# A change to a kernel

A Trainium2 kernel in raw Bass. Each change is traced through the code before it is run; then its result is given, and at the end why.

## The inputs

The reference program's inputs, by name, type and shape:

~~~text
x: float32 [6250, 128]
src: int32 [100000]
dst: int32 [100000]
edge_attr_16: float32 [100000, 16]
edge_attr_64: float32 [100000, 64]
edge_type_16: int32 [100000]
edge_weight: float32 [100000]
node_vec: float32 [6250]
L0_gnn_W_rel: float32 [3, 16, 128, 128]
L0_gnn_b_rel: float32 [3, 128]
L0_gnn_W_loop: float32 [3, 128, 128]
L0_gnn_W_gat: float32 [3, 128, 128]
L0_gnn_attn_l: float32 [3, 4, 32]
L0_gnn_attn_r: float32 [3, 4, 32]
L0_gnn_b_gat: float32 [3, 128]
L0_gnn_W_fuse: float32 [256, 128]
L0_gnn_b_fuse: float32 [128]
L0_gnn_W_gate: float32 [129, 128]
L0_gnn_b_gate: float32 [128]
L1_gnn_W1: float32 [128, 128]
L1_gnn_b1: float32 [128]
L1_gnn_g1: float32 [128]
L1_gnn_bt1: float32 [128]
L1_gnn_We1: float32 [256, 128]
L1_gnn_be1: float32 [128]
L1_gnn_We2: float32 [128, 1]
L1_gnn_be2: float32 [1]
L1_gnn_Wn1: float32 [128, 128]
L1_gnn_bn1: float32 [128]
L1_gnn_Wn2: float32 [128, 1]
L1_gnn_bn2: float32 [1]
L1_gnn_Wg: float32 [256, 128]
L1_gnn_bg: float32 [128]
L1_gnn_g2: float32 [128]
L1_gnn_bt2: float32 [128]
L2_gnn_W_lin: float32 [128, 128]
L2_gnn_W_edge: float32 [128, 16]
L2_gnn_att_src: float32 [1, 4, 32]
L2_gnn_att_dst: float32 [1, 4, 32]
L2_gnn_att_edge: float32 [1, 4, 32]
L2_gnn_bias: float32 [128]
L2_gnn_ln_gamma: float32 [128]
L2_gnn_ln_beta: float32 [128]
L3_gnn_Wt: float32 [1, 64]
L3_gnn_bt: float32 [64]
L3_gnn_Wq1: float32 [128, 128]
L3_gnn_bq1: float32 [128]
L3_gnn_Wk1: float32 [128, 128]
L3_gnn_bk1: float32 [128]
L3_gnn_Wv1: float32 [128, 128]
L3_gnn_bv1: float32 [128]
L3_gnn_We1: float32 [128, 128]
L3_gnn_Wskip1: float32 [128, 128]
L3_gnn_bskip1: float32 [128]
L3_gnn_Wq2: float32 [128, 128]
L3_gnn_bq2: float32 [128]
L3_gnn_Wk2: float32 [128, 128]
L3_gnn_bk2: float32 [128]
L3_gnn_Wv2: float32 [128, 128]
L3_gnn_bv2: float32 [128]
L3_gnn_We2: float32 [128, 128]
L3_gnn_Wskip2: float32 [128, 128]
L3_gnn_bskip2: float32 [128]
~~~

## The kernel

This version passes the check below. Parts that the changes do not touch are left out, as marked.

~~~python
from contextlib import ExitStack
import concourse.bass as bass
from concourse import mybir
F32 = mybir.dt.float32
BF16 = mybir.dt.bfloat16
I32 = mybir.dt.int32
U32 = mybir.dt.uint32
ALU = mybir.AluOpType
ACT = mybir.ActivationFunctionType
AX = mybir.AxisListType.X
P = 128
NODES, EDGES, D = 6250, 100000, 128
# ... lines 13 to 23 left out
GPS = 4
ST = GPS * GT
NGROUPS = (EDGES + NBINS * (GE - 1)) // GE
NSUPER = -(-NGROUPS // GPS)
# ... lines 28 to 34 left out
RING = 4
# ... lines 36 to 43 left out
class Chain:
    def __init__(self, engine, sem, start=0):
        self.engine, self.sem, self.start, self.n = engine, sem, start, 0
    def link(self, ins):
        ins.then_inc(self.sem, 1)
        self.n += 1
        self.engine.wait_ge(self.sem, self.start + self.n)
    def later(self, ins):
        ins.then_inc(self.sem, 1)
        self.n += 1
    def mark(self, ins):
        ins.then_inc(self.sem, 1)
        self.n += 1
        return self.n
    def until(self, mark):
        self.engine.wait_ge(self.sem, self.start + mark)
    def catch_up(self):
        if self.n:
            self.engine.wait_ge(self.sem, self.start + self.n)
    def end(self, per):
        assert self.n == per, self.n
def hold(engine, sem, value):
    if not isinstance(value, int) or value > 0:
        engine.wait_ge(sem, value)
def park(engine):
    engine.nop(nofuse=True)
# ... lines 70 to 98 left out
    def buffer(self, name, shape=(P, NB, D), dt=F32):
        return self.stack.enter_context(self.g.nc.sbuf_tensor(f"{self.name}_{name}", list(shape), dt))
    def gathers_before(self, slots=RING):
        before = list(self.g.seen)
# ... lines 103 to 105 left out
    def semaphore(self, name):
        self.used.append(self.stack.enter_context(self.g.nc.semaphore(f"{self.name}_{name}")))
        return self.used[-1]
# ... lines 109 to 111 left out
        ins = pe.transpose(g.bank[0][:, j * D:(j + 1) * D], src[:, j, :], g.ident[:, :])
# ... lines 113 to 158 left out
    rel = layer is not None
# ... lines 160 to 171 left out
        loaded, wflip, wkept = p.semaphore("weights_in"), p.semaphore("weight_flipped"), p.semaphore("weight_kept")
        tile_ready, flipped, kept = p.semaphore("tile_ready"), p.semaphore("flipped"), p.semaphore("kept")
        z_made, z_kept, rows_ready = p.semaphore("z_made"), p.semaphore("z_kept"), p.semaphore("rows_ready")
        dst_kept, rows_out, chain = p.semaphore("dst_kept"), p.semaphore("rows_out"), p.semaphore("chain")
        loop_made, loop_kept, score_in = p.semaphore("loop_made"), p.semaphore("loop_kept"), p.semaphore("score_in")
        rel_made, even_kept, odd_kept = p.semaphore("rel_made"), p.semaphore("even_kept"), p.semaphore("odd_kept")
# ... lines 178 to 323 left out
        rel, gat, hc = p.buffer("rel"), p.buffer("gat"), p.buffer("hc")
        relT, gatT, denom = p.buffer("relT"), p.buffer("gatT"), p.buffer("denom", (P, NB, HEADS))
        stat, square = p.buffer("stat", (P, 4, NB)), p.buffer("square")
        loaded, tile_ready, flipped, kept = (p.semaphore("weights_in"), p.semaphore("tile_ready"), p.semaphore("flipped"),
                                             p.semaphore("kept"))
        made, gate_in, gate_made, chain = (p.semaphore("product_made"), p.semaphore("gate_in"), p.semaphore("gate_made"),
                                           p.semaphore("chain"))
# ... lines 331 to 370 left out
                def step(t):
                    hold(act, made, M * t)
                    keep_flipped(act, g, relT, flipped, F * t + 1, kept)
                    keep_flipped(act, g, gatT, flipped, F * t + 2, kept)
                    if gated:
                        act.wait_ge(made, M * t + 1)
                        keep_flipped(act, g, relT, flipped, F * t + 3, kept)
                        act.wait_ge(gate_in, t + 1)
                        act.activation(flat(gat), flat(rel), ACT.Sigmoid).then_inc(gate_made, 1)
                    if last:
                        deviation(act, stat, variance_ready, t + 1, deviation_ready)
# ... lines 382 to 424 left out
        loaded, nv_zero, tile_ready, flipped, kept = (p.semaphore("weights_in"), p.semaphore("node_vec_cleared"),
                                                      p.semaphore("tile_ready"), p.semaphore("flipped"), p.semaphore("kept"))
        made, bank_read, rows_ready, rows_out, chain = (p.semaphore("product_made"), p.semaphore("product_read"),
                                                        p.semaphore("rows_ready"), p.semaphore("rows_out"),
                                                        p.semaphore("chain"))
# ... lines 430 to 445 left out
                def step(t):
                    sp.wait_ge(rows_ready, t + 1)
                    park(sp)
                    sp.wait_ge(a_kept, t + 1)
                    park(sp)
                    sp.dma_start(tab[:, bins_of(t), :], row[:, :, :]).then_inc(rows_out, 16)
# ... lines 452 to 456 left out
                def step(t):
                    hold(pe, kept, 2 * t)
                    flip(pe, g, cur, tile_ready, t + 1, flipped)
                    pe.wait_ge(kept, 2 * t + 1)
                    hold(pe, bank_read, 2 * t)
                    product(pe, g, 1, [(curT, w1[:, :])], made)
                    flip(pe, g, hc, h_ready, t + 1, flipped)
                    pe.wait_ge(kept, 2 * t + 2)
                    hold(pe, a_kept, t)
                    product(pe, g, 2, [(curT, we1[:, 0, :])], made)
                    product(pe, g, 3, [(curT, we1[:, 1, :])], made)
# ... lines 468 to 470 left out
                def step(t):
                    hold(act, made, 3 * t)
                    keep_flipped(act, g, curT, flipped, 2 * t + 1, kept)
                    deviation(act, stat, variance_ready, t + 1, deviation_ready)
                    act.wait_ge(made, 3 * t + 1)
                    keep_flipped(act, g, curT, flipped, 2 * t + 2, kept)
                    act.wait_ge(made, 3 * t + 2)
                    hold(act, rows_out, 16 * t)
                    act.activation(row[:, :, D:2 * D], bank_tiles(g, 2), ACT.Copy).then_inc(a_kept, 1)
# ... lines 480 to 517 left out
        gin, gate, square, stat = p.buffer("gin"), p.buffer("gate"), p.buffer("square"), p.buffer("stat", (P, 4, NB))
        loaded, tile_ready, flipped, kept = (p.semaphore("weights_in"), p.semaphore("tile_ready"), p.semaphore("flipped"),
                                             p.semaphore("kept"))
        made, gate_in, gate_made, chain = (p.semaphore("product_made"), p.semaphore("gate_in"), p.semaphore("gate_made"),
                                           p.semaphore("chain"))
# ... lines 523 to 533 left out
                def step(t):
                    hold(pe, kept, 2 * t)
                    flip(pe, g, hc, tile_ready, 2 * t + 1, flipped)
                    pe.wait_ge(kept, 2 * t + 1)
                    flip(pe, g, ag, tile_ready, 2 * t + 2, flipped)
                    pe.wait_ge(kept, 2 * t + 2)
                    hold(pe, gate_in, t)
                    product(pe, g, 1, [(hT, wg[:, 0, :]), (aT, wg[:, 1, :])], made)
# ... lines 542 to 544 left out
                def step(t):
                    hold(act, made, t)
                    keep_flipped(act, g, hT, flipped, 2 * t + 1, kept)
                    keep_flipped(act, g, aT, flipped, 2 * t + 2, kept)
                    act.wait_ge(gate_in, t + 1)
                    act.activation(flat(gate), flat(gin), ACT.Sigmoid).then_inc(gate_made, 1)
                    deviation(act, stat, variance_ready, 2 * t + 1, deviation_ready)
                    deviation(act, stat, variance_ready, 2 * t + 2, deviation_ready)
# ... lines 553 to 583 left out
        loaded, low_ready, low_made, chain = (p.semaphore("weights_in"), p.semaphore("low_ready"), p.semaphore("low_made"),
                                              p.semaphore("chain"))
# ... lines 586 to 594 left out
                def step(t):
                    deviation(act, stat, variance_ready, 2 * t + 1, deviation_ready)
                    act.wait_ge(low_ready, t + 1)
                    act.activation(flat(low), flat(low), ACT.Exp).then_inc(low_made, 1)
                    deviation(act, stat, variance_ready, 2 * t + 2, deviation_ready)
# ... lines 600 to 621 left out
def conv_sources(g, k, inp):
    a, nc = g.a, g.nc
    with Pass(g, f"source3{k}") as p:
# ... lines 625 to 628 left out
        loaded, tile_ready, flipped, kept = (p.semaphore("weights_in"), p.semaphore("tile_ready"), p.semaphore("flipped"),
                                             p.semaphore("kept"))
        made, taken, rows_ready, rows_out, chain = (p.semaphore("product_made"), p.semaphore("products_taken"),
                                                    p.semaphore("rows_ready"), p.semaphore("rows_out"), p.semaphore("chain"))
# ... lines 633 to 639 left out
                def step(t):
                    sp.wait_ge(rows_ready, t + 1)
                    park(sp)
                    sp.dma_start(tab[:, bins_of(t), :], row[:, :, :]).then_inc(rows_out, 16)
# ... lines 644 to 648 left out
                def step(t):
                    hold(pe, taken, t)
                    flip(pe, g, cur, tile_ready, t + 1, flipped)
                    pe.wait_ge(kept, t + 1)
                    for bank, n in ((1, "k"), (2, "v"), (3, "q"), (0, "skip")):
                        product(pe, g, bank, [(curT, w[n][:, :])], made)
# ... lines 655 to 657 left out
                def step(t):
                    hold(act, made, 4 * t)
                    keep_flipped(act, g, curT, flipped, t + 1, kept)
# ... lines 661 to 687 left out
def conv_close(g, last):
    nc = g.nc
    with Pass(g, f"close3{int(last)}") as p:
        y, square, stat = p.buffer("y"), p.buffer("square"), p.buffer("stat", (P, 4, NB))
        denom = p.buffer("denom", (P, NB, HEADS))
        chain, variance_ready, deviation_ready = (p.semaphore("chain"), p.semaphore("variance_ready"),
                                                  p.semaphore("deviation_ready"))
        written = p.semaphore("result_written")
        PER = ATTENDED_LINKS + (3 + NORM_LINKS if last else 1)
        with nc.Block() as block:
            if last:
# ... lines 699 to 702 left out
                def _(sp):
                    sp.wait_ge(chain, NSTEPS * PER)
                    full = (NBINS - 1) * P
                    sp.dma_start(g.out[0:full, :].rearrange("(b p) c -> p b c", p=P), g.x[:, 0:NBINS - 1, :]
                                 ).then_inc(written, 16)
                    sp.dma_start(g.out[full:NODES, :], g.x[0:LAST, NBINS - 1, :]).then_inc(written, 16)
                    sp.wait_ge(written, 32)
            @block.vector
            def _(v):
                def step(t):
                    d = Chain(v, chain, t * PER)
                    attended(v, d, g, t, y, denom)
                    skip = g.acc[:, bins_of(t), 0:D]
                    if last:
                        d.link(v.tensor_tensor(y[:, :, :], y[:, :, :], skip, ALU.add))
                        d.link(v.tensor_tensor(y[:, :, :], y[:, :, :], g.x[:, bins_of(t), :], ALU.add))
                        normalise(v, d, y, square, stat, variance_ready, deviation_ready, t + 1)
                        d.link(v.tensor_scalar(g.x[:, bins_of(t), :], y[:, :, :], 1.0, None, ALU.mult))
                    else:
                        d.link(v.tensor_tensor(g.h[:, bins_of(t), :], y[:, :, :], skip, ALU.add))
                    d.end(PER)
                steps(v, NSTEPS, step)
def superblocks(engine, step):
    def full(q, s):
        n, m = s + 2, s + 1
        step((q + n // RING, n % RING), (q + m // RING, m % RING), (q, s))
    step((0, 0), None, None)
    step((0, 1), (0, 0), None)
    for q in range((NSUPER - 2) // RING):
        for s in range(RING):
            full(q, s)
# ... lines 734 to 750 stand in the diff
    return (qs[0] + (qs[1] + 1) // RING, (qs[1] + 1) % RING)
def tiles_of(u):
    return bass.ds(u * ST, ST)
def load_bins(engine, g, u, first=0, count=GPS):
    at = g.bin_row[0:1, u * GPS + first:u * GPS + first + count]
    _, bins = g.nc.values_load_multi_w_load_instructions(
        at, engines=(engine.engine,), min_val=0, max_val=NBINS - 1,
        skip_runtime_bounds_check_because="the chip bounds every bin number by the last bin where it is made")
    return list(bins)
def make_onehot(v, g, u, onehot, onehot_made, place1=None):
    place1 = g.place1[:, :] if place1 is None else place1
    v.tensor_tensor(onehot[:, :, :], place1.unsqueeze(1).to_broadcast([P, ST, P]),
                    g.places[:, tiles_of(u)].unsqueeze(2).to_broadcast([P, ST, P]), ALU.is_equal
                    ).then_inc(onehot_made, 1)
def gather_rows(pool, g, table, index, ring, rows, ring_kept, sums_made, gathered):
    R, TURN, HALF = len(rows), 4 * RING, 2 * RING
    def fetch(q, half):
        turn, wide = q * 2 + half, HALF * ST
        if isinstance(turn, int):
            wide = min(wide, NTILES - turn * wide)
        pool.tensor_copy(ring[:, half * HALF * ST:half * HALF * ST + wide],
                         index[:, bass.ds(turn * (HALF * ST), wide)]).then_inc(ring_kept, 1)
        pool.wait_ge(ring_kept, turn + 1)
    def one(q, s):
        u = q * TURN + s
        hold(pool, sums_made, GPS * (u - R + 1))
# ... lines 777 to 779 left out
        for j in range(ST):
            pool.indirect_dma_start(out=rows[s % R][:, j, :], out_offset=None, in_=table,
                                    in_offset=bass.IndirectOffsetOnAxis(ap=ring[:, s * ST + j:s * ST + j + 1], axis=0)
                                    ).then_inc(gathered[s % R], 16)
# ... lines 784 to 790 left out
def attention_edges(g, name, table, index, scored_edges=False, conv=None):
    a, nc = g.a, g.nc
    Z = 0 if scored_edges else D
    W = Z + ZW
    A0 = 0 if conv is None and not scored_edges else Z
    ACC0 = D - Z + A0
    with Pass(g, name) as p:
        spare = g.h[:, :, :].rearrange("p b c -> p (b c)")
        rows = [spare[:, s * ST * W:(s + 1) * ST * W].rearrange("p (t c) -> p t c", c=W) for s in range(RING - 1)]
        rows.append(p.buffer("rows3", (P, ST, W))[:, :, :])
        ring = p.buffer("ring", (P, 4 * RING * ST), U32)
        onehot = [p.buffer(f"onehot{s}", (P, ST, P)) for s in range(RING)]
        if conv is None:
            flippedT = [p.buffer(f"onehotT{s}", (P, ST, P), BF16) for s in range(2)]
            narrow = p.buffer("narrow_onehot", (P, ST, P), BF16)
            narrow_made = p.semaphore("narrow_made")
        else:
            room = g.edge_score[:, :, :].rearrange("p t h -> p (t h)")
            flippedT = [p.buffer("onehotT0", (P, ST, P))[:, :, :],
                        room[:, 2 * ST * P:3 * ST * P].rearrange("p (t c) -> p t c", c=P)]
        score = [p.buffer(f"score{s}", (P, ST, HEADS)) for s in range(2)]
        arg, spread = p.buffer("arg", (P, ST, HEADS)), p.buffer("spread", (P, ST, HEADS))
# ... lines 813 to 817 left out
        gathered, seen = g.gathered, p.gathers_before()
        (ring_kept, onehot_made, onehot_flipped, flipped_kept, dst_spread, score_made, score_turned, rising_made, top_made,
         fall_made, top_turned, arg_made, weight_made, weight_kept, rate_made, factor_made, sums_scaled, rows_weighted, sums_made, sums_taken,
         chain, cleared) = (p.semaphore(n) for n in (
# ... lines 822 to 825 left out
        if conv is not None:
            w_e = p.buffer("w_e", (P, D))
            feat = room[:, 0:2 * ST * P].rearrange("p (s c) -> p s c", s=2)
            feat_in = [p.semaphore(f"feat_in{s}") for s in range(2)]
            w_in, half_ready, half_taken = p.semaphore("w_in"), p.semaphore("half_ready"), p.semaphore("half_taken")
        flip_b = g.bank[0]
        narrow_b, dst_b = flip_b[:, 0:512].bitcast(BF16), flip_b[:, 512:512 + 3 * ST * HEADS]
# ... lines 833 to 836 left out
        sum_b = [g.bank[2][:, 512:512 + W - A0], g.bank[3][:, 512:512 + W - A0], g.bank[3][:, 0:W - A0]]
# ... lines 838 to 841 left out
        with nc.Block() as block:
# ... lines 843 to 846 left out
            def _(sp):
                if conv is not None:
                    sp.dma_start(w_e[:, :], a[f"L3_gnn_We{conv}"]).then_inc(w_in, 16)
                def load(q, s):
                    u = q * 2 + s
                    if conv is not None:
                        hold(sp, half_ready, 2 * (u - 1))
                        park(sp)
                        sp.dma_start(feat[:, s, :], g.edge_feat[:, bass.ds(u * (ST * P), ST * P)]
                                     ).then_inc(feat_in[s], 16)
                    hold(sp, top_made, u - 1)
                    park(sp)
                    sp.dma_start(fresh[s][:, :], g.fresh_d[bass.ds(u * SLOTS_SB, SLOTS_SB + 1)].partition_broadcast(HEADS)
                                 ).then_inc(fresh_in[s], 16)
# ... lines 861 to 864 left out
            def _(pe):
                if conv is not None:
                    pe.wait_ge(w_in, 16)
                def flip_onehot(n):
# ... lines 869 to 874 left out
                    else:
                        pe.wait_ge(onehot_made, u + 1)
# ... lines 877 to 879 left out
                    ins.then_inc(onehot_flipped, 1)
                def spread_dst(n, bins):
                    u, s = number(n), n[1] % 2
                    pe.wait_ge(flipped_kept, u + 1)
# ... lines 884 to 888 left out
                    ins.then_inc(dst_spread, 1)
                def spread_half(n, half, bins):
                    u, s = number(n), n[1] % 2
                    if half == 0:
                        pe.wait_ge(flipped_kept, u + 1)
# ... lines 894 to 921 left out
                def sum_group(o, k):
# ... lines 923 to 1009 left out
                def onehot_ahead(n):
                    hold(v, sums_made, GPS * (number(n) - RING + 1))
                    make_onehot(v, g, number(n), onehot[n[1]], onehot_made, place_b if conv is None else None)
# ... lines 1013 to 1130 left out
        at = [i - d for d in range(depth)]
# ... lines 1132 to 1134 left out
def conv_edges(g, name, conv):
    a, nc = g.a, g.nc
    W = D + ZW
    with Pass(g, name) as p:
        spare = g.h[:, :, :].rearrange("p b c -> p (b c)")
        rows = [spare[:, s * ST * W:(s + 1) * ST * W].rearrange("p (t c) -> p t c", c=W) for s in range(RING - 1)]
        rows.append(p.buffer("rows3", (P, ST, W))[:, :, :])
        ring = p.buffer("ring", (P, 4 * RING * ST), U32)
        onehot = [p.buffer(f"onehot{s}", (P, ST * P)) for s in range(2)]
        room = g.edge_score[:, :, :].rearrange("p t h -> p (t h)")
        feat = [room[:, s * ST * P:(s + 1) * ST * P] for s in range(2)]
        onehotT = [p.buffer("onehotT0", (P, ST * P))[:, :], room[:, 2 * ST * P:3 * ST * P]]
# ... lines 1147 to 1157 left out
        gathered, seen = g.gathered, p.gathers_before()
# ... lines 1159 to 1175 left out
        sum_b = [g.bank[3][:, at:at + ZW] for at in (0, 256, 512, 768)]
# ... lines 1177 to 1180 left out
        with nc.Block() as block:
# ... lines 1182 to 1205 left out
                def step(p, n, m):
                    if p:
                        load_features(p)
                    if n:
                        load_marks(n)
                    if m:
                        load_onehot(m)
                stages(sp, step, 3)
            @block.tensor
            def _(pe):
# ... lines 1216 to 1258 left out
                def sum_group(o, k):
# ... lines 1260 to 1293 left out
            def _(act):
# ... lines 1295 to 1303 left out
                def step(p, n, m):
# ... lines 1305 to 1312 left out
                    act.activation(factor[s % 2][:, :], rate[s % 2][:, :], ACT.Identity,
                                   bias=g.cold[:, bass.ds(u, 1)], scale=g.hot[:, bass.ds(u, 1)]).then_inc(factor_made, 1)
# ... lines 1315 to 1322 left out
            def _(v):
# ... lines 1324 to 1335 left out
                def link(m):
                    u, s = number(m), m[1] % 2
                    v.wait_ge(line_made, u + 1)
                    v.tensor_tensor_scan(linked[:, 0:RUNS], line[s][:, 0:RUNS], line_b[:, 0:RUNS], -BIG, ALU.add, ALU.max)
                    v.tensor_tensor_scan(linked[:, LINE - 1:RUNS - 1:-1], line[s][:, :RUNS - 1:-1], line_b[:, :RUNS - 1:-1],
                                         -BIG, ALU.add, ALU.max).then_inc(linked_made, 1)
# ... lines 1342 to 1350 left out
                def convolve_half(n, half):
                    u, s = number(n), n[1]
                    if half == 0:
                        v.wait_ge(gathered[s], seen[s] + 16 * ST * (n[0] + 1))
# ... lines 1355 to 1377 left out
                def weigh_rows(m):
# ... lines 1379 to 1381 left out
                    v.tensor_tensor(zr, zr, weight_t.unsqueeze(3).to_broadcast([P, ST, HEADS, DH]), ALU.mult
                                    ).then_inc(rows_weighted, 1)
                def add_sums(o, k, bins):
                    u = number(o)
                    v.wait_ge(sums_made, GPS * u + k // 2 * 2 + 2)
# ... lines 1387 to 1390 left out
                    v.tensor_tensor(part, part, sum_b[k], ALU.add).then_inc(sums_taken, 1)
                def step(p, n, m, o):
# ... lines 1393 to 1396 left out
                    if o:
                        bins = load_bins(v, g, number(o))
# ... lines 1399 to 1416 left out
                stages(v, step, 4)
def plain_sums(g):
    return g.acc[:, :, :].rearrange("p b c -> p (b c)")[:, 0:NBINS * D].rearrange("p (b c) -> p b c", c=D)
def gated_edges(g):
    a, nc = g.a, g.nc
    W = 2 * D + 1
    with Pass(g, "edges1") as p:
        ring = p.buffer("ring", (P, 4 * RING * ST), U32)
        sums = plain_sums(g)
        spare = g.acc[:, :, :].rearrange("p b c -> p (b c)")[:, NBINS * D:]
# ... lines 1427 to 1433 stand in the diff
        feat = [p.buffer(f"feat{s}", (P, ST, P)) for s in range(2)]
        rel, relT = p.buffer("rel", (P, ST + 1)), p.buffer("relT", (ST + 1, P))
        angle_w = p.buffer("angle_w", (ST + 1, ST, 64))
        room = g.edge_score[:, :, :].rearrange("p t h -> p (t h)")
        featT = room[:, 0:2 * ST * P].rearrange("p (s c) -> p s c", s=2)
        turns, angle = (room[:, at:at + ST * 64] for at in (2 * ST * P, 2 * ST * P + ST * 64))
        gathered, seen = g.gathered, p.gathers_before()
# ... lines 1441 to 1457 stand in the diff
                gather_rows(pool, g, g.table1, g.src_idx, ring, rows, ring_kept,
                            sums_made, gathered)
            @block.sync
            def _(sp):
                load_row(sp, we2, a["L1_gnn_We2"].rearrange("k o -> (o k)"), loaded)
# ... lines 1463 to 1616 stand in the diff
                v.tensor_scalar(wt[:, :], wt[:, :], 1.0 / TWO_PI, None, ALU.mult)
                k.link(v.tensor_scalar(bt[:, :], bt[:, :], 1.0 / TWO_PI, 0.25, ALU.mult, ALU.add))
                k.link(v.tensor_tensor(angle_w[:, :, :], wt[0:ST + 1, :].unsqueeze(1).to_broadcast(wide),
# ... lines 1620 to 1679 stand in the diff
    ctx = ExitStack()
    with ctx:
        def sb(name, shape, dt=F32):
            return ctx.enter_context(nc.sbuf_tensor(name, shape, dt))
        def dram(name, shape, dt=F32):
            return nc.dram_tensor(name, shape, dt, kind="Internal").ap()
        counter = [0]
        def sem(name):
            counter[0] += 1
            return ctx.enter_context(nc.semaphore(f"{name}_{counter[0]}"))
        bank = [ctx.enter_context(nc.psum_tensor(f"bank{i}", [P, 1024], F32)) for i in range(4)]
        rec = dram("rec", [SLOTS, REC])
# ... lines 1692 to 1702 left out
        edge_feat = dram("edge_feat", [P, NTILES * P])
        score_d = dram("score_d", [P, NTILES * HEADS])
        onehot_d, flip_d = dram("onehot_d", [P, NTILES * P]), dram("flip_d", [P, NTILES * P])
        ident = sb("ident", [P, P])
        identb = sb("identb", [P, P], BF16)
        ones = sb("ones", [P, P])
        before = sb("before", [P, P])
# ... lines 1710 to 1715 left out
        acc = sb("acc", [P, NBINS, D + ZW])
# ... lines 1717 to 1721 left out
        rel_t = sb("rel_t", [P, NTILES])
# ... lines 1723 to 1727 left out
        with ExitStack() as ph:
# ... lines 1729 to 1735 left out
            with nc.Block() as block:
# ... lines 1737 to 1741 left out
                def _(sp):
                    full = (NBINS - 1) * P
# ... lines 1744 to 1746 left out
                    sp.dma_start(x[0:LAST, NBINS - 1, :], a["x"][full:NODES, :]).then_inc(counted, 16)
# ... lines 1748 to 1781 left out
        with ExitStack() as ph:
# ... lines 1783 to 1790 left out
            flippedT = region(12, 2)[:, 0:7 * P].rearrange("p (c q) -> p c q", q=P)
# ... lines 1792 to 1821 left out
            def make_hot(v, k, s, T):
                at = bass.ds(k * CH, T)
# ... lines 1824 to 1828 left out
            with nc.Block() as block:
                @block.sync
                def _(sp):
                    for t, name in ((dst_i, "dst"), (src_i, "src"), (type_i, "edge_type_16"), (weight, "edge_weight")):
                        sp.wait_ge(ends_made, 1)
                        sp.dma_start(t[:, 0:FULL], a[name][0:HEAD].rearrange("(p t) -> p t", p=P)).then_inc(lists_in, 16)
                        sp.dma_start(t[0:EDGES - HEAD, FULL:TILES], a[name][HEAD:EDGES].unsqueeze(1)).then_inc(lists_in, 16)
# ... lines 1836 to 2095 left out
                    def load(q, s):
                        k = q * 2 + s
                        hold(sp, taken, k - 1)
                        sp.dma_start(buf[:, s, :].rearrange("p (t r) -> p t r", t=CT),
                                     rv[:, bass.ds(k * CT, CT), :]).then_inc(records_in[s], 16)
# ... lines 2101 to 2246 left out
        g.nc, g.a, g.out, g.sem, g.bank, g.rec, g.edge_feat = nc, a, out, sem, bank, rec, edge_feat
        g.table0, g.table1, g.table2, g.table3 = table0, table1, table2, table3
        g.ident, g.identb, g.place1, g.ones = ident, identb, place1, ones
        g.x, g.h, g.acc, g.dst = x, h, acc, dst
        g.hot, g.cold, g.fresh_d = hot, cold, fresh_d
        g.marks_d, g.lines_d, g.pick, g.head_first, g.head_last = marks_d, lines_d, pick, head_first, head_last
        g.places, g.rel_t, g.edge_score, g.bin_row, g.tw_mean = places, rel_t, edge_score, bin_row, tw_mean
        g.onehot_d, g.flip_d = onehot_d, flip_d
        g.src_idx, g.score_d, g.seen = src_idx, score_d, [0] * RING
        g.gathered = [sem(f"gathered{s}") for s in range(RING)]
# ... lines 2257 to 2298 left out
~~~

## The check

Each version is built for the chip and then run in the instruction-level simulator with its race detector on. The run must end, and the outputs must be finite and agree with the reference within bounds. A version can fail by a data race, a semaphore race, a deadlock, NaN or inf, wrong values, a read of memory that it has not written, or a refusal by the build. The simulator fills memory that was never written with NaN and refuses most reads of bytes that still belong to an earlier tile.

## Change 1, to the kernel above

~~~diff
--- before.py
+++ after.py
@@ -734,17 +734,6 @@
     end = (NSUPER - 2) // RING
     step(None, (end, 1), (end, 0))
     step(None, None, (end, 1))
-def superblock_pairs(engine, step):
-    step((0, 0), None)
-    for s in range(RING):
-        step(after((0, s)), (0, s))
-    full = (NSUPER - 1) // RING
-    for q in range(1, full):
-        for s in range(RING):
-            step(after((q, s)), (q, s))
-    for s in range(NSUPER - 1 - RING * full):
-        step(after((full, s)), (full, s), s < NSUPER - 2 - RING * full)
-    step(None, (full, NSUPER - 1 - RING * full))
 def number(qs):
     return qs[0] * RING + qs[1]
 def after(qs):
@@ -1427,7 +1416,7 @@
         rows = [spare[:, s * ST * W:(s + 1) * ST * W].rearrange("p (t c) -> p t c", c=W) for s in range(RING - 1)]
         rows.append(p.buffer("rows3", (P, ST, W))[:, :, :])
         onehot = [p.buffer(f"onehot{s}", (P, ST, P)) for s in range(RING)]
-        flippedT = p.buffer("onehotT", (P, ST, P))
+        flippedT = [p.buffer(f"onehotT{s}", (P, ST, P)) for s in range(2)]
         we2, be2 = p.buffer("we2", (P, D)), p.buffer("be2", (P, 1))
         dot, gate = p.buffer("dot", (P, ST)), p.buffer("gate", (P, ST))
         wt, bt = p.buffer("wt", (P, 64)), p.buffer("bt", (P, 64))
@@ -1441,17 +1430,22 @@
         message_in = [p.semaphore(f"message_in{s}") for s in range(2)]
         feat_out = [p.semaphore(f"feat_out{s}") for s in range(2)]
         onehot_out = [p.semaphore(f"onehot_out{s}") for s in range(RING)]
-        flip_out = p.semaphore("flip_out")
+        flip_out = [p.semaphore(f"flip_out{s}") for s in range(2)]
         (ring_kept, onehot_made, onehot_flipped, flipped_kept, dst_spread, dst_taken, dot_made, gate_made, rows_weighted,
-         sums_made, sums_taken, chain, loaded, rel_made, rel_flipped, relT_kept, angle_ready, angle_made, cos_made,
-         feat_flipped, featT_kept) = (
+         sums_made, sums_taken, chain, loaded, rel_made, rel_flipped, relT_kept, angle_ready, turns_made, angle_made,
+         cos_made, feat_flipped, featT_kept, weighed) = (
              p.semaphore(n) for n in (
                  "ring_kept", "onehot_made", "onehot_flipped", "flipped_kept", "dst_spread", "dst_taken", "dot_made",
                  "gate_made", "rows_weighted", "sums_made", "sums_taken", "chain", "weights_in", "rel_made", "rel_flipped",
-                 "relT_kept", "angle_ready", "angle_made", "cos_made", "feat_flipped", "featT_kept"))
-        flip_b, dst_b, feat_b, sum_b = g.bank[0], g.bank[1], g.bank[2], [g.bank[3][:, 0:D], g.bank[3][:, 512:512 + D]]
-        angle_b, relT_b = dst_b[:, 0:ST * 64], dst_b[0:ST + 1, 512:512 + P]
+                 "relT_kept", "angle_ready", "turns_made", "angle_made", "cos_made", "feat_flipped", "featT_kept",
+                 "rows_dotted"))
+        flip_b, dst_b = g.bank[0], g.bank[1]
+        angle_b, relT_b = g.bank[2][:, 0:ST * 64], g.bank[2][0:ST + 1, 512:512 + P]
+        sum_b = [g.bank[3][:, at:at + D] for at in (0, D, 512, 512 + D)]
         rec = g.rec.rearrange("(t p) r -> p t r", p=P)
+        def turns_of(engine, step):
+            for i in range(-2, NSUPER + 1):
+                step(*[u if 0 <= u < NSUPER else None for u in (i - 1, i, i + 1, i + 2)])
         with nc.Block() as block:
             @block.gpsimd
             def _(pool):
@@ -1463,154 +1457,131 @@
                 load_row(sp, be2, a["L1_gnn_be2"], loaded)
                 load_row(sp, wt, a["L3_gnn_Wt"].rearrange("o k -> (o k)"), loaded)
                 load_row(sp, bt, a["L3_gnn_bt"], loaded)
-                def load(q, s):
-                    u = q * RING + s
+                def load_message(u):
                     hold(sp, feat_flipped, u - 1)
                     park(sp)
-                    sp.dma_start(feat[s % 2][:, :, 64:128], rec[:, bass.ds(u * ST, ST), 0:64]
-                                 ).then_inc(message_in[s % 2], 16)
-                def store_onehot(q, s):
-                    u = q * RING + s
+                    sp.dma_start(feat[u % 2][:, :, 64:128], rec[:, u * ST:(u + 1) * ST, 0:64]
+                                 ).then_inc(message_in[u % 2], 16)
+                def store_onehot(u):
                     sp.wait_ge(flipped_kept, u + 1)
                     park(sp)
-                    sp.dma_start(g.onehot_d[:, bass.ds(u * (ST * P), ST * P)],
-                                 onehot[s][:, :, :].rearrange("p t c -> p (t c)")).then_inc(onehot_out[s], 16)
-                    sp.dma_start(g.flip_d[:, bass.ds(u * (ST * P), ST * P)],
-                                 flippedT[:, :, :].rearrange("p t c -> p (t c)")).then_inc(flip_out, 16)
-                def store(q, s):
-                    u = q * RING + s
+                    sp.dma_start(g.onehot_d[:, u * (ST * P):(u + 1) * (ST * P)],
+                                 onehot[u % RING][:, :, :].rearrange("p t c -> p (t c)")).then_inc(onehot_out[u % RING], 16)
+                    sp.dma_start(g.flip_d[:, u * (ST * P):(u + 1) * (ST * P)],
+                                 flippedT[u % 2][:, :, :].rearrange("p t c -> p (t c)")).then_inc(flip_out[u % 2], 16)
+                def store_features(u):
                     sp.wait_ge(featT_kept, u + 1)
                     park(sp)
-                    sp.dma_start(g.edge_feat[:, bass.ds(u * (ST * P), ST * P)], featT[:, s % 2, :]
-                                 ).then_inc(feat_out[s % 2], 16)
-                def turn(now, one_on, two_on):
-                    if one_on:
-                        store_onehot(*one_on)
-                    if two_on:
-                        load(*two_on)
-                    store(*now)
-                def further(q, s, n):
-                    return (q + (s + n) // RING, (s + n) % RING)
-                load(0, 0)
-                load(0, 1)
-                store_onehot(0, 0)
-                full = (NSUPER - 2) // RING
-                for s in range(RING):
-                    turn((0, s), further(0, s, 1), further(0, s, 2))
-                for q in range(1, full):
-                    for s in range(RING):
-                        turn((q, s), further(q, s, 1), further(q, s, 2))
-                for s in range(NSUPER - full * RING):
-                    left = NSUPER - full * RING - s
-                    turn((full, s), further(full, s, 1) if left > 1 else None, further(full, s, 2) if left > 2 else None)
+                    sp.dma_start(g.edge_feat[:, u * (ST * P):(u + 1) * (ST * P)], featT[:, u % 2, :]
+                                 ).then_inc(feat_out[u % 2], 16)
+                def step(o, n, f, b):
+                    if o is not None:
+                        store_features(o)
+                    if f is not None:
+                        load_message(f)
+                    if b is not None:
+                        store_onehot(b)
+                turns_of(sp, step)
                 for s in range(2):
                     sp.wait_ge(feat_out[s], 16 * NSUPER // 2)
+                    sp.wait_ge(flip_out[s], 16 * NSUPER // 2)
                 for s in range(RING):
                     sp.wait_ge(onehot_out[s], 16 * -(-(NSUPER - s) // RING))
-                sp.wait_ge(flip_out, 16 * NSUPER)
             @block.tensor
             def _(pe):
-                def flip_onehot(n):
-                    u = number(n)
-                    pe.wait_ge(onehot_made, u + 1)
-                    hold(pe, flipped_kept, u)
+                def flip_onehot(b):
+                    pe.wait_ge(onehot_made, b + 1)
+                    hold(pe, flipped_kept, b)
+                    hold(pe, featT_kept, b - 2)
                     for j in range(ST):
-                        ins = pe.transpose(flip_b[:, j * P:(j + 1) * P], onehot[n[1]][:, j, :], g.ident[:, :])
+                        ins = pe.transpose(flip_b[:, j * P:(j + 1) * P], onehot[b % RING][:, j, :], g.ident[:, :])
                     ins.then_inc(onehot_flipped, 1)
-                def spread(n, bins):
-                    u = number(n)
-                    pe.wait_ge(flipped_kept, u + 1)
-                    hold(pe, angle_made, u)
+                def spread(f, bins):
+                    pe.wait_ge(flipped_kept, f + 1)
+                    hold(pe, dst_taken, f)
                     for j in range(ST):
-                        ins = pe.matmul(dst_b[:, j * P:(j + 1) * P], flippedT[:, j, :],
+                        ins = pe.matmul(dst_b[:, j * P:(j + 1) * P], flippedT[f % 2][:, j, :],
                                         g.dst[:, bass.ds(bins[j // GT], 1), :].rearrange("p b c -> p (b c)"),
                                         start=True, stop=True)
                     ins.then_inc(dst_spread, 1)
                 def turn_rel(n):
-                    u = number(n)
-                    pe.wait_ge(rel_made, u + 1)
-                    pe.wait_ge(dst_taken, u + 1)
+                    pe.wait_ge(rel_made, n + 1)
+                    hold(pe, relT_kept, n)
                     park(pe)
                     pe.transpose(relT_b, rel[:, :], g.ident[:, :]).then_inc(rel_flipped, 1)
                 def make_angle(n):
-                    pe.wait_ge(relT_kept, number(n) + 1)
+                    pe.wait_ge(relT_kept, n + 1)
+                    hold(pe, angle_made, n)
                     park(pe)
                     pe.matmul(angle_b, relT[:, :], angle_w[:, :, :].rearrange("p t k -> p (t k)"), start=True, stop=True
                               ).then_inc(angle_ready, 1)
                 def flip_features(o):
-                    u, s = number(o), o[1] % 2
-                    pe.wait_ge(cos_made, u + 1)
-                    pe.wait_ge(message_in[s], 16 * (o[0] * (RING // 2) + o[1] // 2 + 1))
-                    hold(pe, featT_kept, u)
+                    pe.wait_ge(cos_made, o + 1)
+                    pe.wait_ge(message_in[o % 2], 16 * (o // 2 + 1))
+                    hold(pe, featT_kept, o)
+                    pe.wait_ge(flipped_kept, min(o + 3, NSUPER))
                     for j in range(ST):
-                        ins = pe.transpose(feat_b[:, j * P:(j + 1) * P], feat[s][:, j, :], g.ident[:, :])
+                        ins = pe.transpose(flip_b[:, j * P:(j + 1) * P], feat[o % 2][:, j, :], g.ident[:, :])
                     ins.then_inc(feat_flipped, 1)
                 def sum_group(o, k):
-                    u, s = number(o), o[1]
                     if k == 0:
-                        pe.wait_ge(rows_weighted, u + 1)
-                    hold(pe, sums_taken, GPS * u + k - 1)
+                        pe.wait_ge(rows_weighted, o + 1)
+                    if k % 2 == 0:
+                        hold(pe, sums_taken, GPS * (o - 1) + k + 2)
                     for j in range(k * GT, (k + 1) * GT):
-                        ins = pe.matmul(sum_b[k % 2], onehot[s][:, j, :], rows[s][:, j, 0:D],
+                        ins = pe.matmul(sum_b[k], onehot[o % RING][:, j, :], rows[o % RING][:, j, 0:D],
                                         start=j == k * GT, stop=j == (k + 1) * GT - 1)
                     ins.then_inc(sums_made, 1)
-                def step(n, o, more=True):
-                    if n:
-                        spread(n, load_bins(pe, g, number(n)))
-                    if o:
-                        sum_group(o, 0)
-                        sum_group(o, 1)
-                    if n:
+                def step(o, n, f, b):
+                    if n is not None:
                         turn_rel(n)
-                    if o:
+                    if o is not None:
                         flip_features(o)
-                    if n:
+                    if n is not None:
                         make_angle(n)
-                    if n and more:
-                        flip_onehot(after(n))
-                    if o:
-                        sum_group(o, 2)
-                        sum_group(o, 3)
-                flip_onehot((0, 0))
-                superblock_pairs(pe, step)
+                    if f is not None:
+                        bins = load_bins(pe, g, f)
+                    if o is not None:
+                        for k in range(GPS):
+                            sum_group(o, k)
+                    if f is not None:
+                        spread(f, bins)
+                    if b is not None:
+                        flip_onehot(b)
+                turns_of(pe, step)
             @block.scalar
             def _(act):
                 act.wait_ge(loaded, 64)
-                def keep_onehot(n):
-                    u = number(n)
-                    act.wait_ge(onehot_flipped, u + 1)
-                    hold(act, dst_spread, u)
-                    hold(act, flip_out, 16 * u)
-                    act.activation(flippedT[:, :, :].rearrange("p t c -> p (t c)"), flip_b[:, :], ACT.Copy
+                def keep_onehot(b):
+                    act.wait_ge(onehot_flipped, b + 1)
+                    hold(act, dst_spread, b - 1)
+                    hold(act, flip_out[b % 2], 16 * (b // 2))
+                    act.activation(flippedT[b % 2][:, :, :].rearrange("p t c -> p (t c)"), flip_b[:, :], ACT.Copy
                                    ).then_inc(flipped_kept, 1)
-                def step(n, o, more=True):
-                    if n:
-                        u, s = number(n), n[1] % 2
-                        act.wait_ge(rel_flipped, u + 1)
-                        hold(act, angle_ready, u)
+                def step(o, n, f, b):
+                    if n is not None:
+                        act.wait_ge(rel_flipped, n + 1)
+                        hold(act, angle_ready, n)
                         act.activation(relT[:, :], relT_b, ACT.Copy).then_inc(relT_kept, 1)
-                    if o:
-                        w, r = number(o), o[1] % 2
-                        act.wait_ge(feat_flipped, w + 1)
-                        hold(act, feat_out[r], 16 * (o[0] * (RING // 2) + o[1] // 2))
-                        act.activation(featT[:, r, :], feat_b[:, :], ACT.Copy).then_inc(featT_kept, 1)
-                    if n:
-                        act.wait_ge(dot_made, u + 1)
-                        hold(act, rows_weighted, u)
+                    if o is not None:
+                        act.wait_ge(feat_flipped, o + 1)
+                        hold(act, feat_out[o % 2], 16 * (o // 2))
+                        act.activation(featT[:, o % 2, :], flip_b[:, :], ACT.Copy).then_inc(featT_kept, 1)
+                    if n is not None:
+                        act.wait_ge(dot_made, n + 1)
+                        hold(act, rows_weighted, n)
                         act.activation(gate[:, :], dot[:, :], ACT.Sigmoid, bias=be2[:, 0:1]).then_inc(gate_made, 1)
-                    if n and more:
-                        keep_onehot(after(n))
-                    if n:
-                        act.wait_ge(angle_made, u + 1)
-                        hold(act, feat_flipped, u - 1)
-                        act.activation(feat[s][:, :, 0:64], angle.rearrange("p (t k) -> p t k", t=ST), ACT.Sin,
+                    if b is not None:
+                        keep_onehot(b)
+                    if n is not None:
+                        act.wait_ge(angle_made, n + 1)
+                        hold(act, feat_flipped, n - 1)
+                        act.activation(feat[n % 2][:, :, 0:64], angle.rearrange("p (t k) -> p t k", t=ST), ACT.Sin,
                                        scale=UNDER_TWO_PI).then_inc(cos_made, 1)
-                keep_onehot((0, 0))
-                superblock_pairs(act, step)
+                turns_of(act, step)
             @block.vector
             def _(v):
                 v.wait_ge(loaded, 64)
-                L = 2
                 wide = [ST + 1, ST, 64]
                 k = Chain(v, chain)
                 v.memset(rel[:, ST:ST + 1], 1.0)
@@ -1620,60 +1591,73 @@
                                        g.ident[0:ST + 1, 0:ST].unsqueeze(2).to_broadcast(wide), ALU.mult))
                 k.link(v.scalar_tensor_tensor(angle_w[:, :, :], bt[0:ST + 1, :].unsqueeze(1).to_broadcast(wide),
                                               g.ident[0:ST + 1, ST:ST + 1], angle_w[:, :, :], ALU.mult, ALU.add))
-                def ahead(n):
-                    hold(v, sums_made, GPS * (number(n) - RING + 1))
-                    hold(v, onehot_out[n[1]], n[0] * 16)
-                    make_onehot(v, g, number(n), onehot[n[1]], onehot_made)
                 def take(o, k, bins):
-                    u = number(o)
-                    v.wait_ge(sums_made, GPS * u + k + 1)
-                    hold(v, sums_taken, GPS * u + k)
+                    v.wait_ge(sums_made, GPS * o + k // 2 * 2 + 2)
+                    hold(v, sums_taken, GPS * o + k)
                     acc = sums[:, bass.ds(bins[k], 1), :].rearrange("p b c -> p (b c)")
-                    v.tensor_tensor(acc, acc, sum_b[k % 2], ALU.add).then_inc(sums_taken, 1)
-                def step(n, o, more=True):
-                    if n:
-                        u, s = number(n), n[1]
-                        c = Chain(v, chain, u * L + 3)
-                        v.wait_ge(gathered[s], seen[s] + 16 * ST * (n[0] + 1))
-                        hold(v, rel_flipped, u)
-                        v.tensor_tensor(rel[:, 0:ST], rows[s][:, :, 2 * D], g.rel_t[:, tiles_of(u)], ALU.subtract
-                                        ).then_inc(rel_made, 1)
-                    if o:
-                        w, r = number(o), o[1]
-                        v.wait_ge(gate_made, w + 1)
-                        rh = rows[r][:, :, 0:D]
-                        v.tensor_tensor(rh, rh, gate[:, :].unsqueeze(2).to_broadcast([P, ST, D]), ALU.mult
-                                        ).then_inc(rows_weighted, 1)
-                        bins = load_bins(v, g, w)
-                    if n:
-                        v.wait_ge(dst_spread, u + 1)
-                        ra = rows[s][:, :, D:2 * D]
-                        v.tensor_tensor(ra, ra, dst_b[:, :].rearrange("p (t c) -> p t c", c=D), ALU.add
-                                        ).then_inc(dst_taken, 1)
-                    if o:
+                    v.tensor_tensor(acc, acc, sum_b[k], ALU.add).then_inc(sums_taken, 1)
+                def find_rel(n):
+                    v.wait_ge(gathered[n % RING], seen[n % RING] + 16 * ST * (n // RING + 1))
+                    hold(v, rel_flipped, n)
+                    v.tensor_tensor(rel[:, 0:ST], rows[n % RING][:, :, 2 * D], g.rel_t[:, n * ST:(n + 1) * ST], ALU.subtract
+                                    ).then_inc(rel_made, 1)
+                def weigh(o):
+                    v.wait_ge(gate_made, o + 1)
+                    rh = rows[o % RING][:, :, 0:D]
+                    v.tensor_tensor(rh, rh, gate[:, :].unsqueeze(2).to_broadcast([P, ST, D]), ALU.mult
+                                    ).then_inc(rows_weighted, 1)
+                def ends_of(n):
+                    return rows[n % RING][:, :, D:2 * D]
+                def add_dst(n):
+                    v.wait_ge(dst_spread, n + 1)
+                    v.tensor_tensor(ends_of(n), ends_of(n), dst_b[:, :].rearrange("p (t c) -> p t c", c=D), ALU.add
+                                    ).then_inc(dst_taken, 1)
+                def weigh_ends(n):
+                    v.wait_ge(dst_taken, n + 1)
+                    v.scalar_tensor_tensor(ends_of(n), ends_of(n), 0.0, we2[:, :].unsqueeze(1).to_broadcast([P, ST, D]),
+                                           ALU.max, ALU.mult).then_inc(weighed, 1)
+                def sum_ends(n):
+                    v.wait_ge(weighed, n + 1)
+                    hold(v, gate_made, n)
+                    v.tensor_reduce(dot[:, :], ends_of(n), AX, ALU.add).then_inc(dot_made, 1)
+                def onehot_ahead(b):
+                    hold(v, sums_made, GPS * (b - RING + 1))
+                    hold(v, onehot_out[b % RING], b // RING * 16)
+                    make_onehot(v, g, b, onehot[b % RING], onehot_made)
+                def find_turns(n):
+                    v.wait_ge(angle_ready, n + 1)
+                    v.tensor_scalar(turns, angle_b, 12582912.0, 12582912.0, ALU.add, ALU.subtract).then_inc(turns_made, 1)
+                def find_angle(n):
+                    v.wait_ge(turns_made, n + 1)
+                    hold(v, cos_made, n)
+                    v.tensor_tensor(angle, angle_b, turns, ALU.subtract).then_inc(angle_made, 1)
+                def step(o, n, f, b):
+                    if n is not None:
+                        find_rel(n)
+                    if o is not None:
+                        weigh(o)
+                        bins = load_bins(v, g, o)
+                    if n is not None:
+                        add_dst(n)
+                    if o is not None:
                         take(o, 0, bins)
-                    if n:
-                        v.wait_ge(dst_taken, u + 1)
-                        c.link(v.scalar_tensor_tensor(ra, ra, 0.0, we2[:, :].unsqueeze(1).to_broadcast([P, ST, D]),
-                                                      ALU.max, ALU.mult))
-                        hold(v, gate_made, u)
-                        v.tensor_reduce(dot[:, :], ra, AX, ALU.add).then_inc(dot_made, 1)
-                    if o:
+                    if n is not None:
+                        weigh_ends(n)
+                    if o is not None:
                         take(o, 1, bins)
-                    if n and more:
-                        ahead(after(n))
-                    if n:
-                        v.wait_ge(angle_ready, u + 1)
-                        c.link(v.tensor_scalar(turns, angle_b, 12582912.0, 12582912.0, ALU.add, ALU.subtract))
-                        hold(v, cos_made, u)
-                        v.tensor_tensor(angle, angle_b, turns, ALU.subtract).then_inc(angle_made, 1)
-                    if o:
+                    if n is not None:
+                        sum_ends(n)
+                    if b is not None:
+                        onehot_ahead(b)
+                    if n is not None:
+                        find_turns(n)
+                    if o is not None:
                         take(o, 2, bins)
+                    if n is not None:
+                        find_angle(n)
+                    if o is not None:
                         take(o, 3, bins)
-                    if n:
-                        c.end(L)
-                ahead((0, 0))
-                superblock_pairs(v, step)
+                turns_of(v, step)
 class Shared:
     pass
 def program(nc, a, out):
~~~

### Trace

1. Hunks in order.
 - `superblock_pairs` is removed; `number`, `after` and `tiles_of` stay.
 - `flippedT` becomes two buffers of (P, ST, P) F32.
 - `flip_out` becomes two semaphores; `turns_made` and `weighed` ("rows_dotted") are added.
 - `feat_b` goes, so feature flips use `flip_b` (bank[0]). `angle_b` and `relT_b` move to bank[2]. `sum_b` gets four slices of bank[3].
 - `turns_of` replaces the driver: trip i gives o=i-1, n=i, f=i+1, b=i+2.
 - The sync, tensor, scalar and vector bodies are reordered onto those four stages, with static indices.

2. Sizes. `flip_b[:, j * P:(j + 1) * P]` for j<ST fills 1024 columns, so ST=8, and GPS=4 gives GT=2. A group then holds 256 edges, NBINS is 49, NGROUPS is (100000+49·255)//256=439 and NSUPER is 110, which is even. Each `bank[i]` of 1024 fp32 covers two 2 KiB PSUM banks.

3. Space. One more `flippedT` costs 8·128·4=4096 bytes per partition. Named residents: x, h and dst about 75 KB, acc about 51 KB, edge_score about 14 KB, tile lists about 11 KB, constants a few KB. This pass comes to about 45 KB. That is near 200 KB of about 208 KiB, but some buffers are in omitted lines, so no exact total can be formed. The growth is small.

4. Names. Does anything printed still call `superblock_pairs`? The four calls in this pass are replaced, and `conv_edges` uses `stages`. The attention driver lies partly in omitted lines, which cannot be checked. The names `number`, `feat_b` and `L` are no longer used in the new body. Each new semaphore is unpacked in the order of its name string, 23 on each side.

5. bank[0] sharing. `flip_onehot(b)` waits `flipped_kept` b and `featT_kept` b-2. Before it on the tensor queue, features through o=b-3 were flipped, which is count b-2. For b=3 at i=1 that means 1, the copy of features 0. `flip_features(o)` waits `featT_kept` o and `flipped_kept, min(o + 3, NSUPER)`. Flips through b=o+2 precede it, count o+3; o=0 needs 3, o=107 needs 110, o=109 needs min(112,110)=110. Both directions wait for the ScalarE read.

6. `flippedT` slots. `keep_onehot(b)` overwrites slot b%2 after `dst_spread` ≥ b-1 (spread b-2 done) and `flip_out[b % 2]` ≥ 16·(b//2). For b=2 that is 1 and 16. Could a later DMA fill that count? Store b is issued only after `flipped_kept, u + 1` with u=b, hence after this copy, so only b//2 increments exist. The full count is needed, as the Trainium skill's DMA page requires. Final waits are 16·110//2=880 per slot, and 55 stores happen on each.

7. bank[3]. Slices 0 and 1 share one PSUM bank, 2 and 3 the other. A second `start` clears written-bits in the bank, but group 0 has already finished its two matmuls, and the PSUM page says bits are cleared, not data. Does the vector read bank half 0 while group 1 is being written? `take` waits `GPS * o + k // 2 * 2 + 2`: k=0 and 1 wait 4o+2, k=2 and 3 wait 4o+4. The tensor side, at k=0, waits `sums_taken` 4(o-1)+2, and at k=2 4(o-1)+4. For o=1 these are 2 and 4. No engine pair meets in one bank.

8. bank[2]. Angles take columns 0:512, one PSUM bank; relT takes 512:640, the next. `make_angle(n)` waits `angle_made` n, given by `find_angle(n-1)`, which itself follows `turns_made`, so both readers are finished. `turn_rel(n)` waits `relT_kept` n. `find_turns(n)` overwrites `turns` while `find_angle(n-1)` may read it? Its wait `angle_ready` n+1 follows `angle_made` n, which orders it.

9. bank[1]. `spread(f)` waits `dst_taken` f and `add_dst(n)` waits `dst_spread` n+1. Both cover the whole tensor.

10. Same-engine vector dependences. The VectorE page says a read after a write needs a semaphore: `weigh_ends` waits `dst_taken`, `sum_ends` waits `weighed`, `find_angle` waits `turns_made`, each `take` waits `sums_taken` 4o+k, since two groups may share a bin. `dot` is rewritten after `gate_made` n; `gate` after `rows_weighted` n; `angle` after `cos_made` n; `rel` after `rel_flipped` n.

11. Rows and one-hots. The gather of u waits `sums_made` 4(u-3), superblock u-4 summed. That sum follows `rows_weighted`, `gate_made`, `dot_made`, so `sum_ends` and `find_rel` of u-4 are done. `onehot_ahead(b)` waits `sums_made` 4(b-3) and `onehot_out[b % RING]` 16·(b//4); b=4 needs 4 and 16, and store 4 cannot yet be issued.

12. Features. `load_message(u)` waits `feat_flipped` u-1, flip of u-2. `message_in[o % 2]` 16·(o//2+1): load o+2 needs `feat_flipped` o+1, so the count is unambiguous. Sin writes columns 0:64 after `feat_flipped` n-1. `featT` is rewritten after `feat_out` 16·(o//2).

13. Deadlock, first trips.
 - i=-2: one-hot 0 is made, flipped, kept, stored.
 - i=-1: spread(0) needs `flipped_kept` 1; one-hot 1 follows.
 - i=0: `find_rel(0)`, `turn_rel(0)`, relT copy, `make_angle(0)`; `add_dst(0)` has `dst_spread` 1; spread(1) needs `dst_taken` 1; flip 2 needs `onehot_made` 3, made before `find_turns(0)`. Keep 2, then Sin(0).
 - i=1: `weigh(0)` has `gate_made` 1; `flip_features(0)` has `cos_made` 1; sums of 0 follow; `take(0)` and `take(1)` need 2; `sum_ends(1)` lets gate(1) go; flip 3 needs `featT_kept` 1, already earlier on ScalarE.

14. Middle trip i=50. Tensor: `turn_rel(50)` needs `rel_made` 51, first on vector; `flip_features(49)` needs `cos_made` 50, from ScalarE trip 49; `make_angle(50)` needs relT copy 51, first on ScalarE, and `angle_made` 50 from vector trip 49. Sums of 49 need `rows_weighted` 50 and `sums_taken` 194 and 196, both from trip 49. Vector's `add_dst(50)` needs `dst_spread` 51 from tensor trip 49. ScalarE's keep(52) needs `dst_spread` 51 and store 50, from sync trip 48. Sync's `load_message(51)` needs `feat_flipped` 50, tensor's second act. No cycle.

15. Last trips. i=109 has o=108, n=109, no f or b; i=110 has o=109 only. `bins` are loaded under the same condition that uses them. Final `onehot_out` waits match the stores per slot.

16. Registers and operands. The removed driver also used Python `range`, so `load_bins` was unrolled already; `bins` on the tensor queue live across matmuls that use none. ScalarE copies from PSUM to SBUF, and vector ops take at most one PSUM input, as in `angle_b, turns`.

17. Weighing. The riskiest new access is the feature flip into bank[0], closed by `pe.wait_ge(flipped_kept, min(o + 3, NSUPER))` together with `hold(pe, featT_kept, b - 2)`. The remaining doubts are SBUF space and an unseen caller of the removed driver. The forecast is that this version will pass.

Verdict before the run: it passes the check (chance of passing: 88 in 100).

### Result

The version passed the check. It also gave the right result on a Trainium2 chip.

## Why change 1 passed

A near version failed with a data race:

~~~text
PsumBankConflict: PSUM bank conflict (core 0): DVE READ(bank3) and the earlier PE WRITE(bank3) both use PSUM bank 6, partitions 0-31, and nothing orders them: the earlier instruction is PE instruction #19404 and engine DVE is only synchronized with PE instructions through #19400.
Prior Instruction I-95538 :  PE Matmult out=[dt.float32@bank3_set+256:[[1024, 128], [1, 128]]] in=[dt.float32@acc_set+7557:[[12740, 128], [1, 128]], dt.float32@edges1_onehot0_set+640:[[1024, 128], [1, 128]]] start_tensor_calc=False stop_tensor_calc=True tile_size=(128, 128) tile_position=(0, 0)  update:S[edges1_sums_made]++1
[cut]
~~~

From that version to this one (the hunks that bear on the fault; 3 others are left out):

~~~diff
--- before.py
+++ after.py
@@ -1440,7 +1440,7 @@
                  "relT_kept", "angle_ready", "turns_made", "angle_made", "cos_made", "feat_flipped", "featT_kept",
                  "rows_dotted"))
-        flip_b, dst_b, feat_b = g.bank[0], g.bank[1], g.bank[2]
-        sum_b = [g.bank[3][:, at:at + D] for at in (0, D, 2 * D)]
-        relT_b, angle_b = g.bank[3][0:ST + 1, 3 * D:4 * D], g.bank[3][:, 512:512 + ST * 64]
+        flip_b, dst_b = g.bank[0], g.bank[1]
+        angle_b, relT_b = g.bank[2][:, 0:ST * 64], g.bank[2][0:ST + 1, 512:512 + P]
+        sum_b = [g.bank[3][:, at:at + D] for at in (0, D, 512, 512 + D)]
         rec = g.rec.rearrange("(t p) r -> p t r", p=P)
         def turns_of(engine, step):
@@ -1519,14 +1520,15 @@
                     pe.wait_ge(message_in[o % 2], 16 * (o // 2 + 1))
                     hold(pe, featT_kept, o)
+                    pe.wait_ge(flipped_kept, min(o + 3, NSUPER))
                     for j in range(ST):
-                        ins = pe.transpose(feat_b[:, j * P:(j + 1) * P], feat[o % 2][:, j, :], g.ident[:, :])
+                        ins = pe.transpose(flip_b[:, j * P:(j + 1) * P], feat[o % 2][:, j, :], g.ident[:, :])
                     ins.then_inc(feat_flipped, 1)
                 def sum_group(o, k):
-                    group = GPS * o + k
                     if k == 0:
                         pe.wait_ge(rows_weighted, o + 1)
-                    hold(pe, sums_taken, group - len(sum_b) + 1)
+                    if k % 2 == 0:
+                        hold(pe, sums_taken, GPS * (o - 1) + k + 2)
                     for j in range(k * GT, (k + 1) * GT):
-                        ins = pe.matmul(sum_b[group % len(sum_b)], onehot[o % RING][:, j, :], rows[o % RING][:, j, 0:D],
+                        ins = pe.matmul(sum_b[k], onehot[o % RING][:, j, :], rows[o % RING][:, j, 0:D],
                                         start=j == k * GT, stop=j == (k + 1) * GT - 1)
                     ins.then_inc(sums_made, 1)
@@ -1593,8 +1593,8 @@
                                               g.ident[0:ST + 1, ST:ST + 1], angle_w[:, :, :], ALU.mult, ALU.add))
                 def take(o, k, bins):
-                    v.wait_ge(sums_made, GPS * o + k + 1)
+                    v.wait_ge(sums_made, GPS * o + k // 2 * 2 + 2)
                     hold(v, sums_taken, GPS * o + k)
                     acc = sums[:, bass.ds(bins[k], 1), :].rearrange("p b c -> p (b c)")
-                    v.tensor_tensor(acc, acc, sum_b[(GPS * o + k) % len(sum_b)], ALU.add).then_inc(sums_taken, 1)
+                    v.tensor_tensor(acc, acc, sum_b[k], ALU.add).then_inc(sums_taken, 1)
                 def find_rel(n):
                     v.wait_ge(gathered[n % RING], seen[n % RING] + 16 * ST * (n // RING + 1))
~~~

The fragile place is bank[3], which now holds four running sums. `sum_b` at `(0, D, 512, 512 + D)` puts two 128-column slices in each 2 KiB PSUM bank. `take` waits `GPS * o + k // 2 * 2 + 2`, so VectorE reads only after both groups of the pair are written. `hold(pe, sums_taken, GPS * (o - 1) + k + 2)` at even k keeps TensorE off until both slices have been read.

The near version put its sums at 0, 128 and 256, all in one PSUM bank, and `take` waited only `GPS * o + k + 1`. The message shows I-95538 writing column 256, with `edges1_onehot0_set+640`, so j=5 and k=2. VectorE is synchronized only through #19400. The reading instruction is not named; it is likely a `take` of an earlier slice.

The rule comes from the Trainium skill's PSUM page, and the message agrees: two engines must be kept apart by bank × quadrant, not by address.

The original kernel also waited for `k + 1`. There the slices at 0 and 512 lie in different PSUM banks, and TensorE waited `GPS * u + k - 1` before reusing one.

The trace in hindsight. The forecast was right, for the real cause: step 7 placed the slices in PSUM banks and checked both waits. Step 4 is false: "The four calls in this pass are replaced"; three are, on the tensor, scalar and vector queues, since sync had its own loops. Steps 3 and 4 left space and an unseen caller of `superblock_pairs` open because of omitted lines; the build that passed settles both. Step 17 ranked the shared bank[0] as riskiest, while the printed near failure lies in bank[3]; a run without the two bank[0] waits is not run.

To carry over. When more accumulators are packed into a PSUM tensor, map each slice to its 2 KiB bank and check that a reader waits for every group that may still be written in that bank, and that the next writer waits for every reader of it.
